# A change to a kernel

A Trainium2 kernel in raw Bass for eight cores. Each change is traced through the code before it is run; then its result is given, and at the end why.

## The inputs

The reference program's inputs, by name, type and shape, before any split over the cores:

~~~text
L0_attn_x: float32 [8, 256, 256]
L0_attn_wq: float32 [256, 2048]
L0_attn_wk: float32 [256, 2048]
L0_attn_wv: float32 [256, 2048]
L0_attn_conv_q: float32 [4, 2048]
L0_attn_conv_k: float32 [4, 2048]
L0_attn_conv_v: float32 [4, 2048]
L0_attn_wfa: float32 [256, 128]
L0_attn_wfb: float32 [128, 16]
L0_attn_wb: float32 [256, 16]
L0_attn_wga: float32 [256, 128]
L0_attn_wgb: float32 [128, 2048]
L0_attn_a_log: float32 [16]
L0_attn_dt_bias: float32 [16]
L0_attn_o_norm_w: float32 [128]
L0_attn_wo: float32 [2048, 256]
L0_attn_ln1_w: float32 [256]
L0_attn_ln2_w: float32 [256]
L0_attn_w_gate: float32 [256, 1024]
L0_attn_w_up: float32 [256, 1024]
L0_attn_w_down: float32 [1024, 256]
L0_ffn_router_w: float32 [256, 8]
L0_ffn_Wa: float32 [8, 256, 128]
L0_ffn_Wb: float32 [8, 128, 256]
~~~

## The kernel

This version passes the check below. Parts that the changes do not touch are left out, as marked.

~~~python
from contextlib import ExitStack
import concourse.bass as bass
from concourse import mybir
F32 = mybir.dt.float32
F32R = mybir.dt.float32r
U32 = mybir.dt.uint32
ALU = mybir.AluOpType
ACT = mybir.ActivationFunctionType
AX = mybir.AxisListType
LOG_EXP = "natural_log_exp_and_others"
SILU = "silu_and_others"
CORES = 8
P = 128
T, D = 256, 256
KT = D // P
TT_ = T // P
H, DH = 16, 128
TAPS = 4
# ... lines 19 to 23 left out
PER = 2
UNITS = H // PER
CH = PER * TT_
# ... lines 27 to 29 left out
SUB = 32
SUBS = P // SUB
BATCH = 2
BATCHES = UNITS // BATCH
POOL_SUMS = 6
INVERT_STEPS = 10
SHARE = (0, 0, 9, 11)
ROUND_STEPS = ((2, 7, 0, 0), (0, 3, 2, 2), (0, 1, 3, 0))
FAR_BATCH = 2
PIECES = 8
PIECE = KT * INNER // PIECES
BLOCKS = BATCH * CH * SUBS
# ... lines 42 to 47 stand in the diff
def wait(eng, sem, value):
    if value > 0:
        eng.wait_ge(sem, value)
def spread(ap, shape, axis=2):
    return ap.unsqueeze(axis).to_broadcast(shape)
# ... lines 53 to 65 left out
class Steps:
    def __init__(self, sem):
        self.sem, self.count = sem, 0
    def next(self):
        self.count += 1
        return self.sem, 1
    def wait(self, eng):
        eng.wait_ge(self.sem, self.count)
def three_products(nc, out, left, right, halves, first=True, last=True, right_low=None, **more):
    passes = [(a, b, k) for a, b in ((0, 0), (1, 0), (0, 1)) for k in range(halves)]
    for i, (a, b, k) in enumerate(passes):
# ... lines 77 to 81 left out
def by_chunk(x):
    return x.rearrange("p (c i) -> p c i", c=CH)
def half(ap, second):
    return ap.rearrange("p (b c) i -> p b c i", c=TT_)[:, :, second, :]
def by_tile(bank):
    return bank[:].rearrange("p (t d) -> p t d", t=TT_)
def allocate(nc, ctx):
    def sb(name, shape, dt=F32):
        place[name] = -(-nc.sbuf_base // 32) * 32
        return ctx.enter_context(nc.sbuf_tensor(name, shape, dt))
# ... lines 92 to 126 left out
    g.z = sb("z", [P, TT_, H])
    g.zb = sb("zb", [P, TT_, H])
    g.az = sb("az", [P, TT_, H])
    g.ez = sb("ez", [P, TT_, H])
    g.lz = sb("lz", [P, TT_, H])
    g.ezb = sb("ezb", [P, TT_, H])
    g.softplus = sb("softplus", [P, TT_, H])
    g.decay = sb("decay", [P, H, TT_])
    g.ezb1 = sb("ezb1", [P, TT_, H])
# ... lines 136 to 138 left out
    g.rk = sb("u_rk", [P, UNITS * CH])
    g.cs = sb("u_cs", [P, UNITS * CH])
# ... lines 141 to 147 stand in the diff
    g.ident = sb("ident", [P, P])
    g.ident_r = sb("ident_r", [P, P], F32R)
    g.upto = sb("upto", [P, P])
    g.after = sb("after", [P, P])
# ... lines 152 to 156 left out
    g.onorm = sb("onorm", [P, 1])
# ... lines 158 to 160 left out
    g.gT = room[:].rearrange("p (u n) -> p u n", u=UNITS)
    g.router = sb("router", [P, KT, NE])
    room = sb("projections_or_mlp", [P, WSLOTS * 3 * KT * PER * DH])
# ... lines 164 to 167 left out
    g.wgb = sb("wgb", [LOW, WSLOTS, PER * DH])
    g.wo = sb("wo", [P, OSLOTS, PER, D])
    g.wfa = sb("wfa", [P, KT, LOW])
    g.wga = sb("wga", [P, KT, LOW])
    g.wfb = sb("wfb", [LOW, H])
    g.wbeta = sb("wbeta", [P, KT, H])
    g.a_log = sb("a_log", [P, H])
    g.ea = sb("ea", [P, H])
    g.dtb = sb("dtb", [P, H])
    g.conv_rows = sb("conv_rows", [TAPS * H, 3, P])
    g.taps = sb("conv_taps", [P, 3 * TAPS, H])
# ... lines 179 to 187 left out
    g.gateT = sb("gateT", [LOW, T])
    g.topi = sb("topi", [P, TT_, NE], U32)
    g.hc = [sb(f"hc{i}", [P, N]) for i in range(2)]
    g.beta = sb("beta", [P, H, TT_])
    g.eg = sb("eg", [P, H * TT_])
    g.neg_eg = sb("neg_eg", [P, H * TT_])
    room = sb("masked_decays", [P, GM * N])
    g.gm = [by_chunk(room[:, i * N:(i + 1) * N]) for i in range(GM)]
    g.conv = [sb(f"conv{c}", [P, N]) for c in range(3)]
    g.qT = sb("qT", [P, UNITS, N])
    g.kT = sb("kT", [P, UNITS, N])
    g.vT = sb("vT", [P, UNITS, N])
    g.Pt = sb("Pt", [P, UNITS, CH, P])
    g.Lt = sb("Lt", [P, UNITS, CH, P])
    g.Kd = sb("Kd", [P, UNITS, PER, DH])
# ... lines 203 to 209 left out
    g.F1 = sb("F1", [P, CH, SUB])
    g.F2 = sb("F2", [P, CH, 2 * SUB])
# ... lines 212 to 219 stand in the diff
    g.wo_lo = rounded("wo_lo", "wo", 0, [P, OSLOTS, PER, D])
    g.second = g.hc[0]
    g.act_g = g.conv[0:2]
    g.act_m = g.hc
    g.act_hi = [rounded(f"act_hi{i}", "vT", i * N, [P, N]) for i in range(2)]
    g.act_lo = [rounded(f"act_lo{i}", "vT", (2 + i) * N, [P, N]) for i in range(2)]
# ... lines 226 to 231 left out
    g.wa_parts = [rounded("wa_hi", "kT", 0, [P, KT, NE, RANK]), rounded("wa_lo", low, 0, [P, KT, NE, RANK])]
    g.wb_parts = [rounded("wb_hi", "kT", size, [P, NE, D]), rounded("wb_lo", low, size, [P, NE, D])]
    g.first_hidden = [x[:] for x in (g.hc[0], g.hc[1], g.conv[0], g.conv[1])]
    g.xn_parts = [rounded(f"xnT_{part}", "qT", i * N, [P, KT, T]) for i, part in enumerate(("hi", "lo"))]
    g.hidden = [[rounded(f"hidden{p}_hi", "qT", (2 + p) * N, [P, N]),
                 rounded(f"hidden{p}_lo", "vT", (UNITS // 2 + p) * N, [P, N])] for p in range(PAIRS)]
    g.bank = [ctx.enter_context(nc.psum_tensor(f"bank{i}", [P, N], F32)) for i in range(8)]
# ... lines 239 to 256 left out
        last = nc.vector.bn_stats(stats[:, t, :], x[:, t, :])
# ... lines 258 to 261 left out
        last = nc.vector.bn_aggr(mv[:, t, :], stats[:, t, :])
# ... lines 263 to 271 left out
def norm_vector(nc, dve, g, S, n, x):
    stats_vector(nc, dve, g, S, n, x, "f", g.f_stats, g.f_mv)
    dve.wait_ge(S("rstd"), n + 1)
    for t in range(TT_):
        nc.vector.tensor_scalar(g.xn[:, t, :], x[:, t, :], g.f_mv[:, t, 0:1], g.rstd[:, t:t + 1], ALU.subtract,
                                ALU.mult).then_inc(S("xn"), 1)
    nc.vector.tensor_tensor(g.q1[:], g.f_mv[:, :, 1], g.rstd[:], ALU.mult).then_inc(*g.v.next())
    g.v.wait(dve)
    nc.vector.tensor_tensor(g.q2[:], g.q1[:], g.rstd[:], ALU.mult).then_inc(*g.v.next())
    g.v.wait(dve)
    nc.vector.tensor_scalar(g.q3[:], g.q2[:], float(D), 1e-24, ALU.mult, ALU.max).then_inc(S("q3"), 1)
def router_vector(nc, dve, g, S, n):
# ... lines 284 to 289 left out
        last = nc.vector.max(g.top[:, t, :], g.logits[:, t, :])
# ... lines 291 to 295 left out
        last = nc.vector.max_index(g.topi[:, t, :], g.top[:, t, :], g.logits[:, t, :])
# ... lines 297 to 310 left out
    nc.vector.tensor_tensor(g.hits[:], g.hit0[:], g.hit1[:], ALU.add).then_inc(*g.v.next())
    g.v.wait(dve)
    dve.wait_ge(S("ex"), n + 1)
    nc.vector.tensor_tensor(g.chosen[:], g.ex[:], g.hits[:], ALU.mult).then_inc(*g.v.next())
    g.v.wait(dve)
    nc.vector.tensor_reduce(g.total[:], g.chosen[:], AX.X, ALU.add).then_inc(*g.v.next())
# ... lines 317 to 323 left out
def weigh(nc, dve, g, S, n, e, x, out):
    dve.wait_ge(S("down"), n * NE + e + 1)
    for t in range(TT_):
        if e > 0:
            dve.wait_ge(S("weighed"), (n * NE + e - 1) * TT_ + t + 1)
        nc.vector.scalar_tensor_tensor(
            out=out[:, t, :], in0=down_bank(g, n, e)[:, t * D:(t + 1) * D], scalar=g.comb[:, t, e:e + 1],
            in1=(x if e == 0 else out)[:, t, :], op0=ALU.mult, op1=ALU.add).then_inc(S("weighed"), 1)
# ... lines 332 to 352 left out
        last = nc.vector.tensor_copy(g.taps[:, c * TAPS:(c + 1) * TAPS, :],
                                     g.bank[7][:, c * TAPS * H:(c + 1) * TAPS * H].rearrange("p (t h) -> p t h", t=TAPS))
    last.then_inc(S("taps_T"), 1)
def norm_scalar(nc, act, g, S, n):
# ... lines 357 to 359 left out
    nc.scalar.activation(g.rstd[:], g.lnv[:], ACT.Exp, scale=-0.5).then_inc(S("rstd"), 1)
def length_scalar(nc, act, g, S, n):
    act.wait_ge(S("q3"), n + 1)
    nc.scalar.activation(g.lnq[:], g.q3[:], ACT.Ln, scale=float(2 ** 40)).then_inc(*g.a.next())
    g.a.wait(act)
    nc.scalar.activation(g.rn[:], g.lnq[:], ACT.Exp, scale=-0.5, bias=13.862943611198906).then_inc(S("rn"), 1)
def router_scalar(nc, act, g, S, n):
    act.wait_ge(S("diff2"), n + 1)
    nc.scalar.activation(g.ex[:], g.diff2[:], ACT.Exp).then_inc(S("ex"), 1)
def first_scalar(nc, act, g, S):
    def hidden(p):
        act.wait_ge(S("up"), p + 1)
        nc.scalar.activation(g.first_hidden[p], g.bank[2 + p % 2][:], ACT.Copy).then_inc(S("hc"), 1)
    norm_scalar(nc, act, g, S, 0)
    act.wait_ge(S("xT"), 1)
    nc.scalar.activation(g.xnT[:, 0, :], g.bank[XT_BANKS[0]][:, 0:T], ACT.Copy).then_inc(S("xn_hi"), 1)
# ... lines 376 to 380 left out
def second_scalar(nc, act, g, S):
    norm_scalar(nc, act, g, S, 1)
    act.wait_ge(S("xT"), KT + 1)
    nc.scalar.activation(g.xn_parts[0].rearrange("p k t -> p (k t)"), g.bank[0][:], ACT.Copy).then_inc(S("xn_hi"), 1)
    length_scalar(nc, act, g, S, 1)
    def hidden(p):
# ... lines 387 to 389 left out
        nc.scalar.activation(g.hidden[p][0], g.bank[2 + p % 2][:], ACT.Copy).then_inc(S("hc"), 1)
# ... lines 391 to 480 left out
        for second in range(2):
# ... lines 482 to 490 left out
def gates_vector(nc, dve, g, S):
    for t in range(TT_):
        dve.wait_ge(S("weighed"), (NE - 1) * TT_ + t + 1)
        last = nc.vector.bn_stats(g.a_stats[:, t, :], g.x1[:, t, :])
# ... lines 495 to 498 left out
        last = nc.vector.bn_aggr(g.a_mv[:, t, :], g.a_stats[:, t, :])
    last.then_inc(S("a_mv"), 1)
    dve.wait_ge(S("both"), 1)
    for t in range(TT_):
        nc.vector.tensor_scalar(g.xn[:, t, :], g.x1[:, t, :], g.a_mv[:, t, 0:1], g.both[:, t:t + 1],
                                ALU.subtract, ALU.mult).then_inc(S("hid"), 1)
# ... lines 505 to 512 left out
    nc.vector.tensor_tensor(g.z[:], g.bank[4][:, 0:TT_ * H].rearrange("p (t h) -> p t h", t=TT_),
                            spread(g.dtb[:, :], [P, TT_, H], 1), ALU.add).then_inc(S("z"), 1)
    nc.vector.tensor_scalar(g.zb[:], g.bank[4][:, TT_ * H:2 * TT_ * H].rearrange("p (t h) -> p t h", t=TT_), -1.0, 80.0,
                            ALU.mult, ALU.min).then_inc(S("zb"), 1)
# ... lines 517 to 524 left out
def beta_vector(nc, dve, g, S):
    dve.wait_ge(S("ezb"), 1)
    nc.vector.tensor_scalar(g.ezb1[:], g.ezb[:], 1.0, None, ALU.add).then_inc(*g.v.next())
    g.v.wait(dve)
    nc.vector.reciprocal(g.beta[:].rearrange("p h t -> p t h"), g.ezb1[:]).then_inc(S("beta"), 1)
    dve.wait_ge(S("eg"), 1)
    nc.vector.tensor_scalar(g.neg_eg[:], g.eg[:], -1.0, None, ALU.mult)
def gates_scalar(nc, act, g, S):
    act.wait_ge(S("a_mv"), 1)
    nc.scalar.activation(g.lnr[:], g.a_mv[:, :, 1], ACT.Ln, scale=1.0 + EPS, bias=EPS * LN_EPS).then_inc(*g.a.next())
    g.a.wait(act)
    nc.scalar.activation(g.both[:], g.lnr[:], ACT.Exp, scale=-0.5).then_inc(S("both"), 1)
    nc.scalar.activation(g.lnv2[:], g.a_mv[:, :, 1], ACT.Ln, bias=LN_EPS).then_inc(*g.a.next())
    g.a.wait(act)
    nc.scalar.activation(g.rstd2[:], g.lnv2[:], ACT.Exp, scale=-0.5).then_inc(S("rstd2"), 1)
    act.wait_ge(S("small_in"), SMALL_LOADS * 16)
    nc.scalar.activation(g.ea[:], g.a_log[:], ACT.Exp).then_inc(S("ea"), 1)
    act.wait_ge(S("hidT"), 1)
    for k in range(KT):
        last = nc.scalar.activation(g.hT[:, k, :], g.bank[0][:, k * T:(k + 1) * T], ACT.Copy, scale=g.ln1[:, k:k + 1])
    last.then_inc(S("hT"), 1)
    act.wait_ge(S("low"), 1)
    nc.scalar.activation(g.fa[:], g.bank[6][:, 0:T], ACT.Copy).then_inc(S("fa"), 1)
def gate_functions(nc, act, g, S):
# ... lines 549 to 551 left out
    nc.scalar.activation(g.ez[:], g.az[:], ACT.Exp, scale=-1.0).then_inc(*g.a.next())
# ... lines 553 to 555 left out
    nc.scalar.activation(g.ezb[:], g.zb[:], ACT.Exp).then_inc(S("ezb"), 1)
def warm(nc, g, products, bank=7):
    for _ in range(products):
        nc.tensor.matmul(g.bank[bank][:, 0:P], g.ident[:], g.ident[:], start=True, stop=True)
def taps_tensor(nc, pe, g, S):
    pe.wait_ge(S("conv_in"), 48)
    for c in range(3):
        last = nc.tensor.transpose(g.bank[7][:, c * TAPS * H:(c + 1) * TAPS * H], g.conv_rows[:, c, :],
                                   g.ident[0:TAPS * H, 0:TAPS * H])
    last.then_inc(S("conv_T"), 1)
def gates_tensor(nc, pe, g, S):
    pe.wait_ge(S("taps_T"), 1)
    warm(nc, g, 18)
    for k in range(KT):
        for t in range(TT_):
            pe.wait_ge(S("hid"), t + 1)
            last = nc.tensor.transpose(g.bank[0][:, k * T + t * P:k * T + (t + 1) * P], g.xn[:, t, k * P:(k + 1) * P],
                                       g.ident[:])
# ... lines 574 to 577 left out
    for w, bank in ((g.wfa, 6), (g.wga, 5)):
# ... lines 579 to 581 left out
def gate_products(nc, pe, g, S):
    for t in range(TT_):
        for k in range(KT):
            nc.tensor.matmul(g.bank[4][:, (TT_ + t) * H:(TT_ + t + 1) * H], g.hT[:, k, t * P:(t + 1) * P],
                             g.wbeta[:, k, :], start=(k == 0), stop=(k == KT - 1))
    pe.wait_ge(S("fa"), 1)
    for t in range(TT_):
        last = nc.tensor.matmul(g.bank[4][:, t * H:(t + 1) * H], g.fa[:, t * P:(t + 1) * P], g.wfb[:], start=True,
                                stop=True)
    last.then_inc(S("gates"), 1)
def decay_sums(nc, pe, g, S):
    pe.wait_ge(S("g"), 1)
    nc.tensor.matmul(g.bank[4][:, P:P + H * TT_], g.upto[:], g.decay[:].rearrange("p h t -> p (h t)"), start=True,
                     stop=True).then_inc(S("sums"), 1)
def decay_matrix(nc, pe, g, S, u):
    if u == 0:
        pe.wait_ge(S("gateT"), 1)
        pe.wait_ge(S("taps_T"), 1)
    pe.wait_ge(S("gm"), u + 1)
    wait(pe, S("Pt"), u - 1)
    bank = g.bank[6 + u % 2]
# ... lines 603 to 608 left out
def turn_inverses(nc, pe, g, S, u):
    pe.wait_ge(S(f"y_in{u % YSLOTS}"), (u // YSLOTS + 1) * 16 * SUBS)
    wait(pe, S("Y"), u)
    for c in range(CH):
        last = nc.tensor.transpose(g.bank[1][:, c * P:(c + 1) * P], g.Y[u % YSLOTS][:, c, :], g.ident[:])
    last.then_inc(S("YT"), 1)
def merge_pairs(nc, pe, g, S, a):
    pe.wait_ge(S("TT"), a + 1)
    for c in range(CH):
        for q in (0, 2):
            last = nc.tensor.matmul(g.bank[1][sub(q + 1), c * SUB:(c + 1) * SUB], g.Lt[sub(q), a, c, sub(q + 1)],
                                    g.TT[sub(q), c, sub(q)], start=True, stop=True,
                                    tile_position=(q * SUB, (q + 1) * SUB))
    last.then_inc(S("F"), 1)
def turn_values(nc, pe, g, S, a):
    wait(pe, S("Vn"), a)
    for j in range(CH):
        last = nc.tensor.transpose(g.bank[0][:, j * P:(j + 1) * P], g.vT[:, a, j * P:(j + 1) * P], g.ident[:])
    last.then_inc(S("VT"), 1)
# ... lines 628 to 634 left out
        last = nc.tensor.matmul(bM[sub(1), (CH + c) * SUB:(CH + c + 1) * SUB], Y[sub(1), c, sub(1)],
                                g.F1[sub(1), c, :], start=True, stop=True, tile_position=(SUB, SUB))
# ... lines 637 to 640 left out
        last = nc.tensor.matmul(g.bank[1][LOW_HALF, c * 2 * SUB:(c + 1) * 2 * SUB], g.Lt[UP, a, c, LOW_HALF],
                                g.TT[UP, c, UP], start=True, stop=True, tile_position=(0, 2 * SUB))
# ... lines 643 to 646 left out
        last = nc.tensor.matmul(g.bank[1][UP, c * 2 * SUB:(c + 1) * 2 * SUB], g.F2[LOW_HALF, c, :],
                                g.Y[a % YSLOTS][LOW_HALF, c, LOW_HALF], start=True, stop=True,
                                tile_position=(2 * SUB, 0))
    last.then_inc(S("X'"), 1)
def copy_inverses(nc, act, g, S, u):
    act.wait_ge(S("YT"), u + 1)
    wait(act, S("F'"), u)
    nc.scalar.activation(g.TT[:], by_chunk(g.bank[1][:]), ACT.Copy).then_inc(S("TT"), 1)
# ... lines 655 to 657 left out
        last = nc.scalar.activation(g.F1[sub(q)], g.bank[1][sub(q), 0:CH * SUB].rearrange("p (c i) -> p c i", c=CH),
                                    ACT.Copy)
    last.then_inc(S("F1"), 1)
def copy_merged(nc, act, g, S, a):
# ... lines 662 to 665 left out
    nc.scalar.activation(g.TT[sub(1), :, sub(0)],
                         g.bank[1][sub(1), CH * SUB:2 * CH * SUB].rearrange("p (c i) -> p c i", c=CH),
                         ACT.Copy, scale=-1.0).then_inc(S("merged"), 1)
def copy_lower_half(nc, act, g, S, a):
    act.wait_ge(S("F'"), a + 1)
    nc.scalar.activation(g.F2[LOW_HALF], g.bank[1][LOW_HALF, 0:CH * 2 * SUB].rearrange("p (c i) -> p c i", c=CH),
                         ACT.Copy).then_inc(S("F2"), 1)
# ... lines 673 to 677 left out
def cols(u):
    return slice(u * CH, (u + 1) * CH)
# ... lines 680 to 682 left out
def front_vector(nc, dve, g, S):
# ... lines 684 to 697 left out
    def norm_sums(u):
        dve.wait_ge(S("k2"), u + 1)
        nc.vector.tensor_scalar(g.ssq[:, cols(u)], g.k2[:, cols(u)], EPS, None, ALU.add).then_inc(S("ssq"), 1)
    def norm_inverse(u):
        dve.wait_ge(S("ssq"), u + 1)
        nc.vector.reciprocal(g.rk[:, cols(u)], g.ssq[:, cols(u)]).then_inc(*g.v.next())
    def norm_beta(u):
        g.v.wait(dve)
        nc.vector.tensor_tensor(g.cs[:, cols(u)], g.rk[:, cols(u)],
                                g.beta[:].rearrange("p h t -> p (h t)")[:, cols(u)], ALU.mult).then_inc(*g.v.next())
    def lower(u):
        dve.wait_ge(S("KK"), u + 1)
        g.v.wait(dve)
        dve.wait_ge(S("Pt"), u + 1)
# ... lines 712 to 716 left out
    def scores(u):
        dve.wait_ge(S("KQ"), u + 1)
        dve.wait_ge(S("Kd"), u + 1)
        dve.wait_ge(S("Lt"), u + 1)
        nc.vector.tensor_tensor(g.Pt[:, u], by_chunk(g.bank[6][:]), g.Pt[:, u], ALU.mult).then_inc(S("QK"), 1)
# ... lines 722 to 726 left out
    for r in range(1, UNITS + 1):
# ... lines 728 to 744 left out
        if front:
            tap(r, 2, 0)
            tap(r, 2, 1)
            if r >= POOL_SUMS:
                dve.wait_ge(S("taps"), taps_done(r, 2))
                nc.vector.tensor_tensor(g.conv[2][:], g.conv[2][:], g.second[:], ALU.add).then_inc(S("v_sum"), 1)
def front_scalar(nc, act, g, S):
    def tap(u, c):
        act.wait_ge(S("qkv"), 3 * u + c + 1)
        wait(act, S("qkv_silu"), 3 * (u - 1) + c + 1)
        for s, room in ((0, g.conv[c]), (1, g.second))[:TAPS - VECTOR_TAPS[c]]:
# ... lines 756 to 758 left out
            for hh in range(PER):
                at = hh * T
                last = nc.scalar.activation(room[:, at + s:at + T], g.bank[c][:, at:at + T - s], ACT.Copy,
                                            scale=g.taps[:, c * TAPS + TAPS - 1 - s, u * PER + hh:u * PER + hh + 1])
        last.then_inc(S("tap"), 1)
    def silu(u, c):
# ... lines 765 to 768 left out
        nc.scalar.activation((g.qT, g.kT, g.vT)[c][:, u, :], g.conv[c][:], ACT.Silu).then_inc(S("qkv_silu"), 1)
    def squares(u, bank, ready, room, sums, done):
        act.wait_ge(S(ready), u + 1)
        for j in range(CH):
            last = nc.scalar.activation(room[:, j, :], bank[:, j * P:(j + 1) * P], ACT.Square,
                                        accum_out=sums[:, u * CH + j:u * CH + j + 1])
        last.then_inc(S(done), 1)
    def keys(u):
        act.wait_ge(S("Pt"), u + 1)
        for i in range(PER):
            j = i * TT_
            last = nc.scalar.activation(g.Kd[:, u, i, :], g.bank[3][:, j * P:(j + 1) * P], ACT.Copy,
                                        scale=g.Pt[:, u, j, P - 1:P])
        last.then_inc(S("Kd"), 1)
    def decays(u):
        act.wait_ge(S("D"), u + 1)
        nc.scalar.activation(g.Pt[:, u], by_chunk(g.bank[6 + u % 2][:]), ACT.Exp).then_inc(S("Pt"), 1)
    def square_room(u):
        return by_chunk(g.gT[:, u, :]) if u < UNITS - 1 else by_chunk(g.conv[2][:])
    def gate(u):
        act.wait_ge(S("gate"), u + 1)
        wait(act, S("q2s"), u + (u < UNITS - 1))
        nc.scalar.activation(g.gT[:, u, :], g.bank[7][:], ACT.Silu).then_inc(S("gT"), 1)
    act.wait_ge(S("taps_T"), 1)
    tap(0, 0)
    gate_functions(nc, act, g, S)
    tap(0, 1)
    act.wait_ge(S("sums"), 1)
    nc.scalar.activation(g.eg[:], g.bank[4][:, P:P + H * TT_], ACT.Exp).then_inc(S("eg"), 1)
    tap(0, 2)
    for u in range(UNITS):
        decays(u)
    nc.scalar.preload_act_table_set(SILU)
    act.wait_ge(S("down"), NE)
# ... lines 803 to 831 left out
def front_tensor(nc, pe, g, S):
    def project(u, c):
        pe.wait_ge(S(f"unit_in{u % WSLOTS}"), (u // WSLOTS + 1) * 64)
        wait(pe, S("taps"), taps_done(u - 1, c))
        for hh in range(PER):
            for k in range(KT):
                last = nc.tensor.matmul(g.bank[c][:, hh * T:(hh + 1) * T],
                                        g.wqkv[:, u % WSLOTS, c, k, hh * DH:(hh + 1) * DH], g.hT[:, k, :],
                                        start=(k == 0), stop=(k == KT - 1))
        last.then_inc(S("qkv"), 1)
    def turn(u, bank, x, name):
        for j in range(CH):
            last = nc.tensor.transpose(bank[:, j * P:(j + 1) * P], x[:, u, j * P:(j + 1) * P], g.ident[:])
        last.then_inc(S(name), 1)
    def products(u, bank, x, name):
        for j in range(CH):
            at = slice(j * P, (j + 1) * P)
            last = nc.tensor.matmul(bank[:, at], g.kT[:, u, at], x[:, u, at], start=True, stop=True)
        last.then_inc(S(name), 1)
    def gate(u):
        wait(pe, S("gT"), u)
        for hh in range(PER):
            last = nc.tensor.matmul(g.bank[7][:, hh * T:(hh + 1) * T], g.wgb[:, u % WSLOTS, hh * DH:(hh + 1) * DH],
# ... lines 855 to 863 left out
    for r in range(1, UNITS + 1):
# ... lines 865 to 872 left out
        turn(u, g.bank[3], g.kT, "KT")
        wait(pe, S("Lt"), u)
        products(u, g.bank[5], g.kT, "KK")
# ... lines 876 to 878 left out
            turn_inverses(nc, pe, g, S, 0)
        if front and r > 1:
            project(r, 1)
        wait(pe, S("q2s"), u)
        if u == 0:
            pe.wait_ge(S("eg"), 1)
        turn(u, g.bank[4], g.qT, "QT")
        if not front:
            merge_pairs(nc, pe, g, S, 0)
        wait(pe, S("QK"), u)
        if u == 0:
            pe.wait_ge(S("Pt"), UNITS)
        products(u, g.bank[6], g.qT, "KQ")
        if not front:
            turn_values(nc, pe, g, S, 0)
# ... lines 894 to 910 left out
def invert(eng, ops, own, outer, g, S, z, j):
# ... lines 912 to 919 left out
    wait(eng, own.sem, own.count)
    ops.tensor_tensor(terms, spread(Lb[:, j, j + 1:], shape, 1), spread(Y[:, 0:width, j], shape), ALU.mult
# ... lines 922 to 924 left out
SPLIT_UNITS = UNITS - 2
def back_vector(nc, dve, g, S):
    turns = [(z, j) for z in range(BATCHES) for j in range(SHARE[z])]
    steps = Steps(S("vector_inv"))
    def some_steps(r, part):
        if r < len(ROUND_STEPS):
            for _ in range(min(ROUND_STEPS[r][part], len(turns))):
                invert(dve, nc.vector, steps, g.outer[1], g, S, *turns.pop(0))
    def add_projected(p, hh):
        dve.wait_ge(S("proj"), p + 1 + (hh if p == UNITS - 1 else 0))
        dve.wait_ge(S("fo"), p + 1)
        wait(dve, S("added"), p * PER + hh)
        for t in range(TT_):
            j = hh * TT_ + t
            last = nc.vector.scalar_tensor_tensor(
                out=g.res[:, t, :], in0=g.bank[6 + hh][:, t * D:(t + 1) * D],
                scalar=g.fo[:, p * CH + j:p * CH + j + 1], in1=g.res[:, t, :], op0=ALU.mult, op1=ALU.add)
            if t == TT_ - 1 or (p, hh) == (UNITS - 1, PER - 1):
# ... lines 943 to 948 stand in the diff
            nc.vector.tensor_tensor(half(g.U[b % 2], 0), half(by_chunk(g.bank[2][:]), 0),
                                    spread(g.cs[:, cols(b)].rearrange("p (b c) -> p b c", c=TT_)[:, :, 0],
                                           [P, PER, DH]), ALU.mult).then_inc(S("U0"), 1)
        if 0 <= p < UNITS:
# ... lines 953 to 965 stand in the diff
            dve.wait_ge(S("nk"), 1)
            wait(dve, S("W1"), a - 1)
            nc.vector.tensor_tensor(g.Vn[a % 2], by_chunk(g.bank[0][:]),
                                    spread(g.nk[:, cols(a)], [P, CH, DH]), ALU.mult).then_inc(S("Vn"), 1)
        some_steps(r, 1)
        if 0 <= b < UNITS:
            dve.wait_ge(S("KS"), b + 1)
            for j in (1, 3):
                last = nc.vector.scalar_tensor_tensor(
                    out=g.Vn[b % 2][:, j, :], in0=g.bank[3][:, j * DH:(j + 1) * DH],
                    scalar=g.neg_eg[:, b * CH + j:b * CH + j + 1], in1=g.Vn[b % 2][:, j, :], op0=ALU.mult, op1=ALU.add)
            last.then_inc(S("R1"), 1)
        if 0 <= o < SPLIT_UNITS:
# ... lines 979 to 981 left out
        if 0 <= b < UNITS:
            dve.wait_ge(S("W1"), b + 1)
            nc.vector.tensor_tensor(half(g.U[b % 2], 1), half(by_chunk(g.bank[2][:]), 1),
                                    spread(g.cs[:, cols(b)].rearrange("p (b c) -> p b c", c=TT_)[:, :, 1],
                                           [P, PER, DH]), ALU.mult).then_inc(S("U1"), 1)
# ... lines 987 to 993 stand in the diff
        if r == 0:
            dve.wait_ge(S("q2s"), UNITS)
            nc.vector.tensor_scalar(g.cq[:], g.q2sum[:], EPS, float(DH) * EPS, ALU.add, ALU.mult).then_inc(S("cq"), 1)
        some_steps(r, 2)
        if 0 <= b < SPLIT_UNITS:
# ... lines 999 to 1010 stand in the diff
    act.wait_ge(S("ssq"), UNITS)
    nc.scalar.activation(g.lnk[:], g.ssq[:], ACT.Ln).then_inc(*g.a.next())
    g.a.wait(act)
    nc.scalar.activation(g.nk[:], g.lnk[:], ACT.Exp, scale=0.5).then_inc(S("nk"), 1)
# ... lines 1015 to 1020 stand in the diff
            copy_merged(nc, act, g, S, a)
        if 0 <= b < UNITS:
            act.wait_ge(S("S"), b + 1)
            nc.scalar.activation(g.St[:], half(by_chunk(g.bank[2][:]), 1), ACT.Copy).then_inc(S("St"), 1)
        if a < UNITS:
            copy_lower_half(nc, act, g, S, a)
# ... lines 1027 to 1049 stand in the diff
            copy_inverses(nc, act, g, S, a + 1)
        if 0 <= o < UNITS:
            act.wait_ge(S("eo"), o + 1)
            nc.scalar.activation(g.lno[:, cols(o)], g.eo[:, cols(o)], ACT.Ln).then_inc(*g.a.next())
            g.a.wait(act)
            nc.scalar.activation(g.fo[:, cols(o)], g.lno[:, cols(o)], ACT.Exp, scale=-0.5).then_inc(S("fo"), 1)
def back_tensor(nc, pe, g, S):
    bW, bS, bO = g.bank[2], g.bank[3], g.bank[4]
    def project(o, hh):
        pe.wait_ge(S(f"wo_in{o % OSLOTS}"), (o // OSLOTS + 1) * 16)
        pe.wait_ge(S("OG"), o + 1)
        wait(pe, S("added"), (o - 1) * PER + hh + 1 if o else 0)
        if o == 0:
            pe.wait_ge(S("gT"), UNITS)
            pe.wait_ge(S("QK"), UNITS)
        if o < SPLIT_UNITS:
            pe.wait_ge(S("split_low"), 2 * o + 2)
        for t in range(TT_):
            j = hh * TT_ + t
            out = g.bank[6 + hh][:, t * D:(t + 1) * D]
            if o < SPLIT_UNITS:
                last = three_products(nc, out, lambda part, k: g.og_parts[part][:, o, j * P:(j + 1) * P],
                                      lambda part, k: (g.wo_hi[:, o], g.wo_lo[:, o % OSLOTS])[part][:, hh, :], 1)
            else:
                last = nc.tensor.matmul(out, g.OG[:, j * P:(j + 1) * P], g.wo[:, o % OSLOTS, hh, :], start=True,
# ... lines 1075 to 1080 stand in the diff
        merge, carry, read = a < UNITS, 0 <= b < UNITS, 0 <= o < UNITS
        if carry:
            Yb, Vn, U = g.Y[b % YSLOTS], g.Vn[b % 2], g.U[b % 2]
            pe.wait_ge(S("Y"), b + 1)
            pe.wait_ge(S("Vn"), b + 1)
            wait(pe, S("U1"), b)
# ... lines 1087 to 1101 stand in the diff
        if carry:
            pe.wait_ge(S("U0"), b + 1)
            for i, j in enumerate((0, 2)):
                last = nc.tensor.matmul(bW[:, (j + 1) * DH:(j + 2) * DH], g.Kd[:, b, i, :], U[:, j, :], start=True,
                                        stop=True)
            last.then_inc(S("S"), 1)
        if merge:
            merge_halves(nc, pe, g, S, a)
        if r == 1:
            warm(nc, g, 1)
# ... lines 1112 to 1126 stand in the diff
            project(o, 0)
        if carry:
            pe.wait_ge(S("R1"), b + 1)
            for j in (1, 3):
                last = nc.tensor.matmul(bW[:, j * DH:(j + 1) * DH], Yb[:, j, :], Vn[:, j, :], start=True, stop=True)
            last.then_inc(S("W1"), 1)
        if r == UNITS + 1:
            warm(nc, g, 4, 0)
        if read and r != UNITS:
            project(o, 0)
            project(o, 1)
        if r == 1:
# ... lines 1139 to 1149 stand in the diff
        if a + 1 < UNITS:
            turn_inverses(nc, pe, g, S, a + 1)
def mlp_vector(nc, dve, g, S):
    dve.wait_ge(S("rms2"), 1)
    for t in range(TT_):
        last = nc.vector.tensor_scalar(g.xn[:, t, :], g.res[:, t, :], g.rms2[:, t:t + 1], None, ALU.mult)
    last.then_inc(S("h2"), 1)
    nc.vector.tensor_tensor(g.x2[:], g.x1[:], g.res[:], ALU.add).then_inc(S("x12"), 1)
    for k in range(KT):
        dve.wait_ge(S("h2T"), k + 1)
        nc.vector.scalar_tensor_tensor(out=g.h_parts[1][:, k, :], in0=g.bank[(0, 6)[k]][:, 0:T],
                                       scalar=g.ln2[:, k:k + 1], in1=g.h_parts[0][:, k, :].bitcast(F32), op0=ALU.mult, op1=ALU.subtract
                                       ).then_inc(S("h2_lo"), 1)
    for p in range(NM // 2):
        dve.wait_ge(S("silu"), p + 1)
        dve.wait_ge(S("mup"), p + 1)
        nc.vector.tensor_tensor(g.act_m[p % 2][:], g.bank[3 + p % 2][:], g.act_g[p % 2][:], ALU.mult
# ... lines 1167 to 1173 left out
    nc.vector.tensor_tensor(g.x2[:], g.x2[:], by_tile(g.bank[5]), ALU.add).then_inc(S("x2"), 1)
    dve.wait_ge(S("x2"), 1)
def mlp_scalar(nc, act, g, S):
    for t in range(TT_):
        act.wait_ge(S("added"), UNITS * PER + t)
        last = nc.scalar.activation(g.act_g[0][:, t * D:(t + 1) * D], g.res[:, t, :], ACT.Square,
                                    accum_out=g.ms[:, t:t + 1])
    last.then_inc(S("ms"), 1)
    act.wait_ge(S("ms"), 1)
    nc.scalar.activation(g.lnm[:], g.ms[:], ACT.Ln, scale=1.0 / D, bias=EPS).then_inc(*g.a.next())
    g.a.wait(act)
    nc.scalar.activation(g.rms2[:], g.lnm[:], ACT.Exp, scale=-0.5).then_inc(S("rms2"), 1)
# ... lines 1186 to 1190 left out
    for p in range(NM // 2 + 1):
# ... lines 1192 to 1195 left out
        if p > 0:
            act.wait_ge(S("act_m"), p)
            wait(act, S("mdown"), p - 2)
            nc.scalar.activation(g.act_hi[(p - 1) % 2], g.act_m[(p - 1) % 2][:], ACT.Copy).then_inc(S("act_hi"), 1)
    nc.scalar.preload_act_table_set(LOG_EXP)
def mlp_tensor(nc, pe, g, S):
    pe.wait_ge(S("added"), UNITS * PER + TT_ - 1)
# ... lines 1203 to 1209 left out
    def up(p):
        for w, bank, sem, used in ((g.gate_parts, 1, "mgate", "silu"), (g.up_parts, 3, "mup", "act_m")):
# ... lines 1212 to 1220 left out
            last.then_inc(S(sem), 1)
# ... lines 1222 to 1255 left out
def program(nc, d):
    with ExitStack() as ctx:
        S = Semaphores(nc, ctx)
# ... lines 1259 to 1263 left out
        def _(sp):
# ... lines 1265 to 1269 left out
            for dst, src in ((g.a_log, d["a_log"]), (g.dtb, d["dt_bias"])):
                sp.dma_start(dst[:], src.rearrange("(a h) -> a h", a=1).to_broadcast([P, H])).then_inc(S("small_in"), 16)
# ... lines 1272 to 1275 left out
            sp.dma_start(g.onorm[:], d["o_norm_w"].rearrange("(p a) -> p a", a=1)).then_inc(S("small_in"), 16)
            for c, src in enumerate((d["conv_q"], d["conv_k"], d["conv_v"])):
                sp.dma_start(g.conv_rows[:, c, :], src.rearrange("t (h p) -> (t h) p", p=P)).then_inc(S("conv_in"), 16)
            def load_front(u):
                n = slice(u * PER * DH, (u + 1) * PER * DH)
                for c, w in enumerate((d["wq"], d["wk"], d["wv"])):
                    sp.dma_start(g.wqkv[:, u % WSLOTS, c], w[:, n].rearrange("(k p) n -> p k n", p=P)
                                 ).then_inc(S(f"unit_in{u % WSLOTS}"), 16)
            def load_gate(u):
                sp.dma_start(g.wgb[:, u % WSLOTS, :], d["wgb"][:, u * PER * DH:(u + 1) * PER * DH]
                             ).then_inc(S(f"unit_in{u % WSLOTS}"), 16)
            def load_out(u):
                sp.dma_start(g.wo[:, u % OSLOTS], d["wo"][u * PER * DH:(u + 1) * PER * DH, :].rearrange(
# ... lines 1289 to 1293 left out
                load_out(u)
            shape = "(z s i c r) x -> z s i c r x"
# ... lines 1296 to 1301 stand in the diff
                    sp.dma_start(Ld[u // BATCH, s, u % BATCH].rearrange("c r x -> r c x"),
                                 g.Lt[s * SUB:(s + 1) * SUB, u, :, s * SUB:(s + 1) * SUB]
# ... lines 1304 to 1329 left out
                sp.wait_ge(S("gate"), u - WSLOTS + 1)
                load_gate(u)
# ... lines 1332 to 1341 stand in the diff
                    blocks_in(u // BATCH)
                if u == 5:
# ... lines 1344 to 1364 left out
            sp.wait_ge(S("OG"), UNITS)
# ... lines 1366 to 1371 left out
        def _(pool):
            nc.gpsimd.memset(g.ident[:], 0.0).then_inc(*g.p.next())
            nc.gpsimd.memset(g.upto[:], 1.0).then_inc(*g.p.next())
# ... lines 1375 to 1377 left out
            nc.gpsimd.affine_select(out=g.ident[:], in_=g.ident[:], compare_op=ALU.not_equal, fill=1.0, base=0,
                                    pattern=[[-1, P]], channel_multiplier=1).then_inc(S("masks"), 1)
            nc.gpsimd.affine_select(out=g.upto[:], in_=g.upto[:], compare_op=ALU.is_ge, fill=0.0, base=0,
# ... lines 1381 to 1393 left out
                                        ).then_inc(*g.p.next())
            g.p.wait(pool)
# ... lines 1396 to 1407 stand in the diff
            pool.wait_ge(S("down"), NE)
            nc.gpsimd.memset(g.second[:].rearrange("p (h t) -> p h t", h=PER)[:, :, 0:1], 0.0
# ... lines 1410 to 1414 left out
            turns = [(z, j) for z in range(BATCHES) for j in range(SHARE[z], SUB - 1)]
            steps = Steps(S("inv"))
            for u in range(1, POOL_SUMS):
                if u >= 3:
                    for z, j in turns[:INVERT_STEPS]:
# ... lines 1420 to 1426 stand in the diff
            second_pool(nc, pool, g, S)
        @block.vector
# ... lines 1429 to 1460 left out
def ffn_masks(nc, dve, g, S):
# ... lines 1462 to 1464 left out
    nc.vector.tensor_copy(g.ident_r[:], g.ident[:]).then_inc(S("masks_r"), 1)
# ... lines 1466 to 1468 left out
def kernel(**inputs):
# ... lines 1470 to 1474 left out
    shared, dram = {}, {}
    for pre, names in (("L0_attn_", _INS), ("L0_ffn_", _FFN_INS)):
        for name in names:
            a = _np.ascontiguousarray(inputs[pre + name])
            shared[f"in_{name}_dram"] = a
            dram[name] = nc.dram_tensor(f"in_{name}_dram", a.shape, _mybir.dt.from_np(a.dtype),
                                        kind="ExternalInput").ap()
# ... lines 1482 to 1487 stand in the diff
    r = _run(nc, [{**shared, "in_x_dram": x[b]} for b in range(CORES)], core_ids=list(range(CORES)))
    return _np.stack([r.results[b]["out_dram"] for b in range(CORES)])
~~~

## The check

Each version is built for the chip and then run in the instruction-level simulator with its race detector on. The run must end, and the outputs must be finite and agree with the reference within bounds. A version can fail by a data race, a semaphore race, a deadlock, NaN or inf, wrong values, a read of memory that it has not written, or a refusal by the build. The simulator fills memory that was never written with NaN and refuses most reads of bytes that still belong to an earlier tile.

## Change 1, to the kernel above

~~~diff
--- before.py
+++ after.py
@@ -42,6 +42,8 @@
 SETS = P // BLOCKS
 WIDE = SUB // SETS
 YSLOTS = 4
+EGB = 2
+LATE_GROWN = (14, 28, 46)
 EPS = 1e-6
 LN_EPS = 1e-5
 FAR = -30720.0
@@ -141,7 +143,6 @@
     g.cq = sb("u_cq", [P, UNITS * CH])
     g.lnk = sb("u_lnk", [P, UNITS * CH])
     g.nk = sb("u_nk", [P, UNITS * CH])
-    g.so = sb("u_so", [P, UNITS * CH])
     g.eo = sb("u_eo", [P, UNITS * CH])
     g.lno = sb("u_lno", [P, UNITS * CH])
     g.fo = sb("u_fo", [P, UNITS * CH])
@@ -212,8 +213,7 @@
     g.Vn = [by_chunk(x[:]) for x in g.hc]
     g.U = [by_chunk(x[:]) for x in g.conv[0:2]]
     g.St = sb("St", [P, PER, DH])
-    g.QS = sb("QS", [P, CH, DH])
-    g.O = by_chunk(g.conv[2][:])
+    g.egb = sb("egb", [P, EGB, PER, P])
     g.OG = g.xnT[:].rearrange("p k t -> p (k t)")
     g.og_parts = [rounded("og_hi", "experts_or_gates", 0, [P, UNITS, N]), rounded("og_lo", "Pt", 0, [P, UNITS, N])]
     g.wo_hi = rounded("wo_hi", "qT", 0, [P, UNITS, PER, D])
@@ -943,6 +943,13 @@
                 last.then_inc(S("added"), 1)
     for r in range(UNITS + 3):
         a, b, o, p = r, r - 1, r - 2, r - 3
+        if 0 <= o < UNITS:
+            dve.wait_ge(S("Om"), o + 1)
+            dve.wait_ge(S("gT"), o + 1)
+            wait(dve, S("proj"), o)
+            nc.vector.scalar_tensor_tensor(out=g.bank[5][:] if o < SPLIT_UNITS else g.OG, in0=g.bank[4][:],
+                                           scalar=g.onorm[:, 0:1], in1=g.gT[:, o, :], op0=ALU.mult, op1=ALU.mult
+                                           ).then_inc(S("OG"), 1)
         if 0 <= b < UNITS:
             dve.wait_ge(S("W0"), b + 1)
             wait(dve, S("Om"), b - 1)
@@ -953,13 +960,6 @@
             add_projected(p, 0)
             if o != UNITS - 1:
                 add_projected(p, 1)
-        if 0 <= o < UNITS:
-            dve.wait_ge(S("OT"), o + 1)
-            dve.wait_ge(S("gT"), o + 1)
-            wait(dve, S("proj"), o)
-            nc.vector.scalar_tensor_tensor(out=g.bank[5][:] if o < SPLIT_UNITS else g.OG, in0=g.bank[5][:],
-                                           scalar=g.onorm[:, 0:1], in1=g.gT[:, o, :], op0=ALU.mult, op1=ALU.mult
-                                           ).then_inc(S("OG"), 1)
         some_steps(r, 0)
         if a < UNITS:
             dve.wait_ge(S("VT"), a + 1)
@@ -987,7 +987,7 @@
         if 0 <= o < UNITS:
             dve.wait_ge(S("so"), o + 1)
             dve.wait_ge(S("cq"), 1)
-            nc.vector.scalar_tensor_tensor(out=g.eo[:, cols(o)], in0=g.so[:, cols(o)], scalar=1.0 / DH,
+            nc.vector.scalar_tensor_tensor(out=g.eo[:, cols(o)], in0=g.bank[3][:, 0:CH], scalar=1.0 / DH,
                                            in1=g.cq[:, cols(o)], op0=ALU.mult, op1=ALU.add).then_inc(S("eo"), 1)
         if o == UNITS - 1:
             add_projected(p, 1)
@@ -999,12 +999,6 @@
             dve.wait_ge(S("split_high"), 2 * b + 1)
             nc.vector.tensor_tensor(g.wo_lo[:, b % OSLOTS], g.wo[:, b % OSLOTS], g.wo_hi[:, b].bitcast(F32), ALU.subtract
                                     ).then_inc(S("split_low"), 1)
-        if 0 <= b < UNITS:
-            dve.wait_ge(S("Om"), b + 1)
-            dve.wait_ge(S("QSo"), b + 1)
-            wait(dve, S("OT"), b)
-            wait(dve, S("so"), b)
-            nc.vector.tensor_tensor(g.O, by_chunk(g.bank[4][:]), g.QS[:], ALU.add).then_inc(S("O"), 1)
         some_steps(r, 3)
 def key_lengths(nc, act, g, S):
     nc.scalar.preload_act_table_set(LOG_EXP)
@@ -1015,6 +1009,9 @@
 def back_scalar(nc, act, g, S):
     for r in range(1, UNITS + 2):
         a, b, o = r, r - 1, r - 2
+        if 0 <= o < UNITS:
+            act.wait_ge(S("Om"), o + 1)
+            nc.scalar.activation(g.vT[:, o, :], g.bank[4][:], ACT.Square).then_inc(S("squared"), 1)
         if a < UNITS:
             copy_pairs(nc, act, g, S, a)
         if a < UNITS:
@@ -1027,23 +1024,10 @@
         if 0 <= o < SPLIT_UNITS:
             act.wait_ge(S("OG"), o + 1)
             nc.scalar.activation(g.og_parts[0][:, o, :], g.bank[5][:], ACT.Copy).then_inc(S("split_high"), 1)
-        if 0 <= o < UNITS:
-            act.wait_ge(S("O"), o + 1)
-            for j in range(CH):
-                last = nc.scalar.activation(g.vT[:, o, j * P:(j + 1) * P], g.O[:, j, :], ACT.Square,
-                                            accum_out=g.so[:, o * CH + j:o * CH + j + 1])
-            last.then_inc(S("so"), 1)
-        if 0 <= b < UNITS:
-            act.wait_ge(S("QSm"), b + 1)
-            wait(act, S("O"), b)
-            act.wait_ge(S("QS_blank"), 1)
-            for j in (1, 3):
-                last = nc.scalar.activation(g.QS[:, j, :], g.bank[4][:, j * DH:(j + 1) * DH], ACT.Copy,
-                                            scale=g.eg[:, b * CH + j:b * CH + j + 1])
-            last.then_inc(S("QSo"), 1)
         if a < UNITS:
             copy_halves(nc, act, g, S, a)
         if 0 <= b < SPLIT_UNITS:
+            act.wait_ge(S("QSm"), b + 1)
             act.wait_ge(S(f"wo_in{b % OSLOTS}"), (b // OSLOTS + 1) * 16)
             nc.scalar.activation(g.wo_hi[:, b], g.wo[:, b % OSLOTS], ACT.Copy).then_inc(S("split_high"), 1)
         if a + 1 < UNITS:
@@ -1075,6 +1059,13 @@
                                         stop=True)
         if hh == PER - 1 or o == UNITS - 1:
             last.then_inc(S("proj"), 1)
+    def square_sums(o):
+        pe.wait_ge(S("squared"), o + 1)
+        wait(pe, S("eo"), o)
+        for j in range(CH):
+            last = nc.tensor.matmul(bS[:, j:j + 1], g.vT[:, o, j * P:(j + 1) * P], g.upto[:, P - 1:P], start=True,
+                                    stop=True)
+        last.then_inc(S("so"), 1)
     turn_inverses(nc, pe, g, S, 1)
     for r in range(1, UNITS + 2):
         a, b, o = r, r - 1, r - 2
@@ -1087,15 +1078,12 @@
             for j in (0, 2):
                 last = nc.tensor.matmul(bW[:, j * DH:(j + 1) * DH], Yb[:, j, :], Vn[:, j, :], start=True, stop=True)
             last.then_inc(S("W0"), 1)
+        if merge:
+            turn_values(nc, pe, g, S, a)
+            merge_pairs(nc, pe, g, S, a)
         if read:
-            pe.wait_ge(S("O"), o + 1)
-            wait(pe, S("OG"), o)
-            for j in range(CH):
-                last = nc.tensor.transpose(g.bank[5][:, j * P:(j + 1) * P], g.O[:, j, :], g.ident[:])
-            last.then_inc(S("OT"), 1)
+            square_sums(o)
         if merge:
-            merge_pairs(nc, pe, g, S, a)
-            turn_values(nc, pe, g, S, a)
             finish_pairs(nc, pe, g, S, a)
         if r == 1:
             warm(nc, g, 2)
@@ -1112,15 +1100,20 @@
         if carry:
             pe.wait_ge(S("St"), b + 1)
             wait(pe, S("R1"), b)
-            wait(pe, S("O"), b)
             if b == 0:
                 pe.wait_ge(S("Kd"), UNITS)
                 pe.wait_ge(S("q2s"), UNITS)
-            for x, bank, sem in ((g.kT, bS, "KS"), (g.qT, bO, "QSm")):
-                for i, j in enumerate((1, 3)):
-                    last = nc.tensor.matmul(bank[:, j * DH:(j + 1) * DH], x[:, b, j * P:(j + 1) * P], g.St[:, i, :],
-                                            start=True, stop=True)
-                last.then_inc(S(sem), 1)
+            for i, j in enumerate((1, 3)):
+                last = nc.tensor.matmul(bS[:, j * DH:(j + 1) * DH], g.kT[:, b, j * P:(j + 1) * P], g.St[:, i, :],
+                                        start=True, stop=True)
+            last.then_inc(S("KS"), 1)
+            pe.wait_ge(S("qg"), b + 1)
+            wait(pe, S("OG"), b)
+            wait(pe, S("squared"), b)
+            for i, j in enumerate((1, 3)):
+                last = nc.tensor.matmul(bO[:, j * P:(j + 1) * P], g.St[:, i, :], g.qT[:, b, j * P:(j + 1) * P],
+                                        start=True, stop=False, skip_group_check=True)
+            last.then_inc(S("QSm"), 1)
         if merge:
             finish_halves(nc, pe, g, S, a)
         if r == UNITS:
@@ -1139,11 +1132,11 @@
             warm(nc, g, 1)
         if carry:
             pe.wait_ge(S("U1"), b + 1)
-            pe.wait_ge(S("QSo"), b + 1)
             if b == 0:
                 pe.wait_ge(S("QK"), UNITS)
             for j in range(CH):
-                last = nc.tensor.matmul(bO[:, j * DH:(j + 1) * DH], g.Pt[:, b, j, :], U[:, j, :], start=True, stop=True)
+                last = nc.tensor.matmul(bO[:, j * P:(j + 1) * P], U[:, j, :], g.Pt[:, b, j, :], start=(j % TT_ == 0),
+                                        stop=True, skip_group_check=True)
             last.then_inc(S("Om"), 1)
         if r == UNITS:
             project(o, 1)
@@ -1296,6 +1289,15 @@
             size = dict(z=BATCHES, s=SUBS, i=BATCH, c=CH, r=SUB)
             Ld, Yd = (x.rearrange(shape, **size) for x in (d["l_dram"], d["y_dram"]))
             l_flat, y_flat = (x.rearrange("(z b r) x -> z b r x", z=BATCHES, r=SUB) for x in (d["l_dram"], d["y_dram"]))
+            def growth_out():
+                sp.wait_ge(S("eg"), 1)
+                sp.dma_start(d["e_dram"].rearrange("h p -> p h"), g.eg[:].rearrange("p (h t) -> p h t", t=TT_)[:, :, 1]
+                             ).then_inc(S("eg_out"), 16)
+            def growth_in(u):
+                sp.wait_ge(S("eg_out"), 16)
+                wait(sp, S("qg"), u - EGB + 1)
+                sp.dma_start(g.egb[:, u % EGB], d["e_dram"][u * PER:(u + 1) * PER].rearrange("(a h) p -> a h p", a=1)
+                             .to_broadcast([P, PER, P])).then_inc(S(f"eg_in{u % EGB}"), 16)
             def blocks_out(u):
                 sp.wait_ge(S("Lt"), u + 1)
                 for s in range(SUBS):
@@ -1332,10 +1334,15 @@
             def load_next_out(u):
                 sp.wait_ge(S("proj"), u - OSLOTS + 1)
                 load_out(u)
+            growth_out()
+            for u in range(EGB):
+                growth_in(u)
             for u in range(UNITS):
                 if u + WSLOTS < UNITS:
                     load_next_front(u + WSLOTS)
                 blocks_out(u)
+                if u >= EGB:
+                    growth_in(u)
                 if u == 5:
                     inverses_out(0)
                 if u % BATCH == BATCH - 1 and u < UNITS - 1:
@@ -1396,12 +1403,16 @@
             for x in g.Y:
                 last = nc.gpsimd.memset(x[:], 0.0)
             last.then_inc(S("blank"), 1)
-            nc.gpsimd.memset(g.QS[:], 0.0).then_inc(S("QS_blank"), 1)
             def masked_decays(u):
                 wait(pool, S("D"), u - GM + 1)
                 nc.gpsimd.tensor_tensor(g.gm[u % GM], spread(g.upto[:, :], [P, CH, P], 1),
                                         spread(g.decay[:].rearrange("p h t -> p (h t)")[:, cols(u)], [P, CH, P]),
                                         ALU.mult).then_inc(S("gm"), 1)
+            def grown_queries(u):
+                pool.wait_ge(S("KQ"), u + 1)
+                pool.wait_ge(S(f"eg_in{u % EGB}"), (u // EGB + 1) * 16)
+                second = g.qT[:, u].rearrange("p (h t i) -> p h t i", h=PER, t=TT_)[:, :, 1, :]
+                nc.gpsimd.tensor_tensor(second, second, g.egb[:, u % EGB], ALU.mult).then_inc(S("qg"), 1)
             def sum_v(u):
                 pool.wait_ge(S("taps"), taps_done(u, 2))
                 nc.gpsimd.tensor_tensor(g.conv[2][:], g.conv[2][:], g.second[:], ALU.add).then_inc(S("v_sum"), 1)
@@ -1420,7 +1431,10 @@
                         invert(pool, nc.gpsimd, steps, g.outer[0], g, S, z, j)
                     turns = turns[INVERT_STEPS:]
                 sum_v(u)
-            for z, j in turns:
+                grown_queries(u - 1)
+            for i, (z, j) in enumerate(turns):
+                if i in LATE_GROWN:
+                    grown_queries(POOL_SUMS - 1 + LATE_GROWN.index(i))
                 invert(pool, nc.gpsimd, steps, g.outer[0], g, S, z, j)
             split_mlp(nc, pool, g, S)
             pool.wait_ge(S("KS"), UNITS)
@@ -1482,6 +1496,7 @@
     x = _np.ascontiguousarray(inputs["L0_attn_x"])
     dram["x"] = nc.dram_tensor("in_x_dram", (T, D), F32, kind="ExternalInput").ap()
     dram["out"] = nc.dram_tensor("out_dram", (T, D), F32, kind="ExternalOutput").ap()
+    dram["e_dram"] = nc.dram_tensor("e_dram", (H, P), F32).ap()
     for name in ("l_dram", "y_dram"):
         dram[name] = nc.dram_tensor(name, (BATCHES * BLOCKS * SUB, SUB), F32).ap()
     program(nc, dram)
~~~

### Trace

1. The diff, hunk by hunk.
- Constants `EGB = 2` and `LATE_GROWN = (14, 28, 46)`.
- `g.so`, `g.QS` and `g.O` go. `g.egb` [P, 2, 2, 128] arrives, and its 2 KiB per partition equals what QS held.
- back_vector: the OG block moves to the round's start, reads `g.bank[4]` and waits on `Om`. `eo` reads `g.bank[3][:, 0:CH]`. The `O` add goes.
- back_scalar: a Square of all of bank 4 into `g.vT[:, o, :]` signals `squared`. The per-chunk `so` squares and the QS copies go. The `wo_hi` copy gains a `QSm` wait.
- back_tensor: new `square_sums(o)` into bank 3, columns 0..3. `turn_values` runs before `merge_pairs`. The transposes of O go. QSm becomes St.T @ qT with `stop=False`. Om becomes U.T @ Pt with `start=(j % TT_ == 0)`.
- SP: `growth_out`, `growth_in`, semaphores `eg_out`, `eg_in0/1`. Pool: `grown_queries`, semaphore `qg`. DRAM: `e_dram` [16, 128].

2. Are the names and layouts sound? `growth_out` sends `g.eg` viewed as (h t) at t = 1, [P, 16], into e_dram after `eg`. `growth_in` waits `eg_out` 16 before it reads e_dram, so the store has landed. `egb` slot u % 2 receives heads 2u and 2u+1, broadcast over partitions. `grown_queries` takes the second chunk of each head of `qT[:, u]`, shape [P, 2, 128], matching egb. Both operands are in SBUF, which GpSimd may access.

3. Can the growth chain lock up? `growth_in(2)` waits qg 1, which is `grown_queries(0)` in Pool's trip u = 1. `growth_in(4)` waits qg 3, from Pool trip 3; that trip also inverts ten turns of z = 0, whose blocks SP brings at the odd trip u = 1, before its trip 4. Pool has 31 + 31 + 22 + 20 = 104 turns and uses 30 before the late loop, so 74 remain. Late turn 0 is z = 0, 1..31 are z = 1, and 32..53 are z = 2. `grown_queries(5)`, `(6)` and `(7)` come at 14, 28 and 46. SP's `growth_in(7)` needs qg 6, reached at late turn 14 inside z = 1, whose blocks come at SP trip 3. Turn 46 needs z = 2, brought at trip 5, and eg_in of unit 7, issued at trip 7. `inverses_out(0)` at SP trip 5 comes after `growth_in(5)`, and the eg_in of unit 4 that Pool needs has been issued by then. No cycle appears in the printed lines.

4. Could the egb slot or its semaphore be shared by two flights? Unit u + 2's load waits qg u + 1, after Pool's read of the slot and hence after the previous 16 arrived. Each slot has its own semaphore, so there is one load in flight per count.

5. Does scaling qT disturb another reader? `pool.wait_ge(S("KQ"), u + 1)` places it after the score products, and QT was issued before those on PE, where matmuls complete in order. The next reader is QSm, behind `pe.wait_ge(S("qg"), b + 1)`. `wo_hi` shares qT's bytes: unit b takes PER * D = 512 columns, the same as qT's unit b. The new `act.wait_ge(S("QSm"), b + 1)` keeps that overwrite behind the last read.

6. Bank 3 holds KS in columns 128..255 and 384..511 and now the sums in 0..3. In round 2, `square_sums(0)` writes after PE's round-1 wait on R1 1, so DVE's first KS read is over. In round 3, `wait(pe, S("eo"), o)` asks eo 1, and DVE issues eo(0) after R1(1), which its own reads precede. KS(b) follows `square_sums(o)` in a round; its `start=True` clears bits but not data, as the Trainium skill's PSUM page states, so columns 0..3 survive. DVE reads them after R1(b), which waited for KS(b). In round 9 there is no KS, and eo waits on so alone. The ones vector is `upto[:, P-1:P]`: decay_sums uses upto as a prefix-sum operand, so its last column is all ones.

7. Is the transposed result consistent? QSm gives [dv, token] from St [dk, dv] and qT [dk, token]. Om gives U.T @ Pt, also [dv, token]. onorm is per partition dv, and gT matches. The OG instruction has one PSUM tensor input (bank 4) and one SBUF input. The Square sums over dv through the matmul. These agree in layout.

8. Do QSm and Om accumulate? For b = 0, bank 4 is one 512-column fp32 bank, and outputs span all 128 partitions. The skill's PSUM page says a first matmul of a group clears the written bits of the whole 2 KiB bank on the quadrants it writes, and that a later matmul without the flag overwrites where the bit is clear. Here `start` is that flag.
- QSm j = 1, `start=True`: clears the bank, then sets bits 128..255.
- QSm j = 3, `start=True`: clears the bank, bits of 128..255 included, then sets 384..511.
- Om j = 0, `start=(0 % 2 == 0)`, True: clears the bank, 384..511 included, then sets 0..127.
- Om j = 1, start False: bits of 128..255 are clear, so U.T @ Pt overwrites the QSm data.
- Om j = 2, start True: clears the bank, sets 256..383.
- Om j = 3, start False: bits of 384..511 are clear, so it overwrites too.

9. Can anything restore those bits? Between QSm and Om no printed matmul writes bank 4, and vector or scalar accesses do not change the bits. `skip_group_check=True` alters no flag. The middle unit b = 4 and last b = 7 run the same six matmuls. Every second chunk of every head thus loses its term from the carried state, St.T @ (qT · eg). First chunks are right. The lost values were finite, and what replaces them is finite.

10. Are bank 4's accesses ordered? PE's next QSm waits `OG` b and `squared` b, so writes are behind both readers. The two readers, DVE's OG and ACT's Square, both wait only for `Om` o + 1 and nothing orders one against the other. The skill counts two engines reading one bank and quadrant as a collision on the chip. Overlap depends on timing: DVE also waits gT and proj, and ACT comes from its previous round. Whether the race detector reports two reads is not shown.

11. Remaining moves. `turn_values` before `merge_pairs` writes bank 0 behind `wait(pe, S("Vn"), a)`, which PE already met for W0. The Square overwrites `vT[:, o]` two rounds after VT(o) read it. Bank 5 is rewritten by OG(o+1) after DVE, in the lines left out at 979 to 981, is expected to have met ACT's split_high; those lines cannot be checked. split_high counts stay 1, then 2 and 3 per round, which agrees with 2b + 1.

12. Weighing. The cleared written bits in bank 4 act on every schedule and drop the inter-chunk part of the output for half the tokens, finite but wrong. The read-against-read overlap on bank 4 is possible and less sure to be reported. The forecast is a run that ends with finite outputs that disagree with the reference.

Verdict before the run: it gives wrong values (chance of passing: 10 in 100).

### Result

The version was refused by the build.

~~~text
ValueError: Your last dimension for e_dram ap.ap=[[1, 128], [128, 16]] isn't contiguous! This results in O(n) DMAs for 1 element each. Fix or silence with `dma_start(..., allow_slow_non_contiguous=True)` or `with nc.allow_non_contiguous_dma(reason=...)`, which add [1, 1] padding
  line 1502, in kernel: program(nc, dram)
  line 1256, in program: @block.sync
  line 1337, in _: growth_out()
  line 1294, in growth_out: sp.dma_start(d["e_dram"].rearrange("h p -> p h"), g.eg[:].rearrange("p (h t) -> p h t", t=TT_)[:, :, 1]
~~~

## Trying a fix

The build refuses `growth_out`, which change 1 added. Viewing `e_dram` [16, 128] as "h p -> p h" gives the message's `[[1, 128], [128, 16]]`: its last dimension has 16 elements 128 apart, so each element needs its own descriptor. The source view also steps by 2. `growth_in` reads contiguous rows. The store needs head-major rows on chip. `decay_sums` can produce them as decay.T @ upto for second chunks; ACT exponentiates them into `egb`, which is free until `eg_out` reaches 16, so no space is added. Step 8 found a fault behind this refusal: the starts of QSm and Om clear bank 4's written bits before Om adds. Running each head's QSm and its Om back to back, before the other chunk's start, cures that.

~~~diff
--- before.py
+++ after.py
@@ -592,4 +592,5 @@
 def decay_sums(nc, pe, g, S):
     pe.wait_ge(S("g"), 1)
+    nc.tensor.matmul(g.bank[4][0:H, 2 * P:3 * P], g.decay[:, :, 1], g.upto[:], start=True, stop=True)
     nc.tensor.matmul(g.bank[4][:, P:P + H * TT_], g.upto[:], g.decay[:].rearrange("p h t -> p (h t)"), start=True,
                      stop=True).then_inc(S("sums"), 1)
@@ -795,4 +796,5 @@
     tap(0, 1)
     act.wait_ge(S("sums"), 1)
+    nc.scalar.activation(g.egb[0:H, 0, 0, :], g.bank[4][0:H, 2 * P:3 * P], ACT.Exp)
     nc.scalar.activation(g.eg[:], g.bank[4][:, P:P + H * TT_], ACT.Exp).then_inc(S("eg"), 1)
     tap(0, 2)
@@ -1108,11 +1110,4 @@
                                         start=True, stop=True)
             last.then_inc(S("KS"), 1)
-            pe.wait_ge(S("qg"), b + 1)
-            wait(pe, S("OG"), b)
-            wait(pe, S("squared"), b)
-            for i, j in enumerate((1, 3)):
-                last = nc.tensor.matmul(bO[:, j * P:(j + 1) * P], g.St[:, i, :], g.qT[:, b, j * P:(j + 1) * P],
-                                        start=True, stop=False, skip_group_check=True)
-            last.then_inc(S("QSm"), 1)
         if merge:
             finish_halves(nc, pe, g, S, a)
@@ -1135,7 +1130,14 @@
             if b == 0:
                 pe.wait_ge(S("QK"), UNITS)
-            for j in range(CH):
-                last = nc.tensor.matmul(bO[:, j * P:(j + 1) * P], U[:, j, :], g.Pt[:, b, j, :], start=(j % TT_ == 0),
-                                        stop=True, skip_group_check=True)
+            pe.wait_ge(S("qg"), b + 1)
+            wait(pe, S("OG"), b)
+            wait(pe, S("squared"), b)
+            for i, j in enumerate((1, 3)):
+                carried = nc.tensor.matmul(bO[:, j * P:(j + 1) * P], g.St[:, i, :], g.qT[:, b, j * P:(j + 1) * P],
+                                           start=True, stop=False)
+                nc.tensor.matmul(bO[:, j * P:(j + 1) * P], U[:, j, :], g.Pt[:, b, j, :], start=False, stop=True)
+                last = nc.tensor.matmul(bO[:, (j - 1) * P:j * P], U[:, j - 1, :], g.Pt[:, b, j - 1, :], start=True,
+                                        stop=True)
+            carried.then_inc(S("QSm"), 1)
             last.then_inc(S("Om"), 1)
         if r == UNITS:
@@ -1292,6 +1294,5 @@
             def growth_out():
                 sp.wait_ge(S("eg"), 1)
-                sp.dma_start(d["e_dram"].rearrange("h p -> p h"), g.eg[:].rearrange("p (h t) -> p h t", t=TT_)[:, :, 1]
-                             ).then_inc(S("eg_out"), 16)
+                sp.dma_start(d["e_dram"][:, :], g.egb[0:H, 0, 0, :]).then_inc(S("eg_out"), 16)
             def growth_in(u):
                 sp.wait_ge(S("eg_out"), 16)
~~~

Both sides of the store now have 16 rows of 128 contiguous elements. The `eg` increment follows both Exps, and all loads of `egb` wait for the store. Each accumulation in bank 4 closes before another start clears bits. QSm moves behind U1, which does not depend on the ACT copy that waits for QSm, so no new cycle is visible. Risks are bank 4 columns 256 to 383 in left-out code, the two unordered bank readers, and other unseen faults. A pass is more likely than not. Chance of passing: 66 in 100.

The patched version failed with a data race.

~~~text
PsumBankConflict: PSUM bank conflict (core 0): DVE READ(bank4) and the earlier Activation READ(bank4) both use PSUM bank 4, partitions 0-31, and nothing orders them: the earlier instruction is Activation instruction #236 and engine DVE is only synchronized with Activation instructions through #234. Two engines may not access one 2048-byte PSUM bank within the same 32-partition quadrant at the same time, reads included and whether or not their bytes overlap (here partitions 0-127 on Activation and 0-127 on DVE): the bank is one single-ported RAM per partition and the hardware does not arbitrate. On trn2 the NEFF runs to completion and NRT reports TRAINIUM_NC_ERROR_TYPE_PSUM_COLLISION (NRT_EXEC_COMPLETED_WITH_ERR, code 1004), a colliding read can return corrupted data and a colliding Activation or DVE write is mostly dropped; measured for every pairing of a PE write, an Activation read or write and a DVE read or write in one block, clean across quadrants and across banks. Order the two with a semaphore wait, or put them on different banks. (neuron-cc's scheduler fences such pairs, in a
~~~

### A second try, on top of the first

The refusal of `growth_out` is gone, and another fault now shows, most likely the pair of step 10: DVE and Activation both read bank 4 on partitions 0 to 127. In back_scalar, the Square waits only for `Om` o + 1; in back_vector, the `OG` product waits for `Om` o + 1, `gT` and `proj`. None of these orders it after that Square. Activation #236 is likely the Square, one of whose predecessors, #234, is the last that DVE has met. Change 1 set this off by giving both engines PE's output bank in place of `g.O` and bank 5. A repair must keep the reads apart. DVE waiting for `squared` o + 1 does so: Square opens its round on ACT, and ACT's preceding round needs nothing from this DVE round. PE already waits for both readers before rewriting the bank.

~~~diff
--- before.py
+++ after.py
@@ -948,4 +948,5 @@
         if 0 <= o < UNITS:
             dve.wait_ge(S("Om"), o + 1)
+            dve.wait_ge(S("squared"), o + 1)
             dve.wait_ge(S("gT"), o + 1)
             wait(dve, S("proj"), o)
~~~

For every unit, the Square finishes before DVE opens bank 4, and PE writes it again only after `OG` and `squared`. ACT reaches round 9, so all 8 counts arrive and the last wait can be met. ACT's earlier rounds depend on DVE only through that engine's earlier rounds, so no cycle is visible. The first run stopped before values were compared, so the accumulation order and left-out users of banks 3 and 5 remain risks, but a pass looks likely. Chance of passing: 80 in 100.

The patched version passed the check.

The pass confirms that no build, ordering or value fault is left that the check can see; the patched version was not run on a chip. The wait orders the two readers of bank 4 and gives up their overlap. A wait on `OG` before the Square looks like another place for it. Moving QSm behind `U1` gives up its earlier place. No run tested that hunk alone. That no cycle arises rested partly on left-out lines.

## Why change 1 failed

The deciding rule comes from the first message: the builder demands a contiguous last dimension on a DMA unless told otherwise. Before the change no growth went through DRAM: ACT scaled the QS copies by `g.eg` per partition, so these lines held no such transfer.

The second rule comes from the second message: two engines may not use one PSUM bank in the same quadrant unordered, reads included. Before the change bank 4 was safe. ACT copied QSm's chunks out, Om followed behind `QSo`, and only DVE read its result, for the `O` add. The squares took `g.O` from SBUF.

On a chip. The build refuses this version, so no program exists and nothing reaches a chip.

The trace in hindsight. Step 2 went wrong. It followed `growth_out` through names, shapes and the wait on `eg_out`, and asked whether the layout was consistent, but never whether the DMA was legal. It assumed that matching [128, 16] shapes sufficed. The rearranged view already showed the stride; that the builder raises an error is shown only by the message.

Step 12 therefore ranked a run-time fault ahead of the build. Step 10 found the unordered readers and left open whether the detector reports two reads; the second run shows that it does. Step 12 then ranked that overlap below the cleared bits. Steps 8 and 9 found those bits in bank 4, and no run reported them, because the first try mended them together with the store. The patched version does not have that fault: each head's QSm and its Om now stand next to each other.

To carry over. When a change adds a DMA with a rearranged or sliced operand, write out the step and count of the last dimension on both sides; equal shapes do not show that it is contiguous, and this builder refuses a last step of 128 unless told otherwise. When two engines come to read one PSUM bank in the same 32-partition quadrant, look for a wait between them as for a write.
